# A change to a kernel

A Trainium2 kernel in raw Bass. Each change is traced through the code before it is run; then its result is given, and at the end why.

## The inputs

From the reference program:

~~~python
kernel_name = 'mk_lm_tower_d1_tok_ids1024_r4_fa41df'
~~~

The reference program's inputs, by name, type and shape:

~~~text
x: int32 [16, 256]
L0_tok_emb: float32 [8000, 256]
L0_tok_w_q: float32 [256, 256]
L0_tok_w_k: float32 [256, 256]
L0_tok_w_v: float32 [256, 256]
L0_tok_pos_enc: float32 [512, 256]
L0_attn_ln_w: float32 [256]
L0_attn_ln_b: float32 [256]
L0_attn_in_proj_w: float32 [1288, 256]
L0_attn_conv_w: float32 [768, 4]
L0_attn_conv_b: float32 [768]
L0_attn_dt_bias: float32 [8]
L0_attn_A_log: float32 [8]
L0_attn_D: float32 [8]
L0_attn_norm_w: float32 [512]
L0_attn_out_proj_w: float32 [256, 512]
L0_ffn_w_router: float32 [256, 8]
L0_ffn_w1: float32 [8, 256, 1024]
L0_ffn_w2: float32 [8, 1024, 256]
L0_ffn_bias: float32 [1, 1, 256]
~~~

## The kernel

This version passes the check below. Parts that the changes do not touch are left out, as marked.

~~~python
import concourse.bass as bass
from concourse import mybir
from contextlib import ExitStack
F32 = mybir.dt.float32
F32R = mybir.dt.float32r
BF16 = mybir.dt.bfloat16
I32 = mybir.dt.int32
U32 = mybir.dt.uint32
ALU = mybir.AluOpType
ACT = mybir.ActivationFunctionType
AX = mybir.AxisListType
P = 128
# ... lines 13 to 24 left out
    def now(self, r, p, step=None):
        step = self.steps if step is None else step
        return r.value(2 * self.steps, self.credit - 2 * self.steps + p * self.steps + step)
# ... lines 28 to 35 left out
    def now(self, r, p):
        return r.value(self.per_turn, self.credit)
# ... lines 38 to 40 left out
class Chain:
# ... lines 42 to 48 left out
    def wait(self, count=None):
# ... lines 50 to 54 left out
    def close(self):
        assert self.count == self.links, self.count
# ... lines 57 to 69 left out
def lm_block(nc, tokens, emb, w_qT, w_kT, w_v, pos_encT, ln_w, ln_b, in_wT, conv_w, conv_b, dt_bias, A_log,
# ... lines 71 to 98 left out
    with ExitStack() as ctx:
# ... lines 100 to 155 left out
        def shared(later, *sooner):
            with ExitStack() as own:
                one = [sb(f"{later[0]}{p}", later[1], later[2], own) for p in range(2)]
# ... lines 159 to 198 left out
        first.close()
# ... lines 200 to 217 left out
        second.close()
        bank = [[ctx.enter_context(nc.psum_tensor(f"bank{p}{i}", [P, 512], F32)) for i in range(4)]
# ... lines 220 to 254 left out
        btg_psum = signal("btg_psum"); bs_ready = signal("bs_ready"); gm_ready = signal("gm_ready")
# ... lines 256 to 309 left out
        XS_BANK, YD_BANK, YT_BANK = (2, 1), (1, 0), (3, 1)
# ... lines 311 to 598 left out
            def experts(r, last):
                add_results(r * 2 - 1, 0)
                if last:
                    pool.wait_ge(slot_info, NE)
                    fetch_sums()
                    write_sums()
                else:
                    add_results(r * 2, 1)
            run_experts(g.Fori, experts)
        @block.scalar
        def _(act):
            sc = nc.scalar
            act.wait_ge(s_wqk, 1)
            sc.activation(wqk[:, :, :].rearrange("p k n -> p (k n)"), bank[0][0][:, :], ACT.Copy,
                          scale=float(DM) ** -0.5).then_inc(s_wqk, 1)
            def copy(dst, src, signal_, func=ACT.Copy, **kw):
                sc.activation(dst, src, func, **kw).then_inc(signal_, 1)
            def flat(t):
                return t.rearrange("p a b -> p (a b)")
            def query_side(r, p):
                act.wait_ge(tT_psum[p], tT_psum.now(r, p))
                copy(flat(tT[p][:, :, :]), bank[p][1][:, :], tT_ready[p])
            def score_exps(r, p):
                act.wait_ge(nmax_ready[p], nmax_ready.now(r, p))
                for c in range(KD):
                    ins = sc.activation(probs[p][:, c, :], bank[p][3][:, c * L:(c + 1) * L], ACT.Exp,
                                        bias=nmax[p][:, c:c + 1], accum_out=rsum[p][:, c:c + 1])
                ins.then_inc(probs_ready[p], 1)
            def normed(r, p):
                act.wait_ge(hn_coef[p], hn_coef.now(r, p))
                for c in range(KD):
                    ins = sc.activation(hn[p][:, c, :], bank[p][0][:, c * DM:(c + 1) * DM], ACT.Identity,
                                        scale=lnr[p][:, 1, c:c + 1], bias=shift[p][:, 1, c:c + 1])
                ins.then_inc(hn_ready[p], 1)
            def norm_2(t, p):
                act.wait_ge(nm2_ready[p], nm2_ready.now(t, p))
                act.wait_ge(rows_free[p], rows_free.before(t, p))
                for c in range(KD):
                    ins = sc.activation(rows[p][:, c, 0:DM], h2[p][:, c, :], ACT.Identity,
                                        scale=lr2[p][:, c:c + 1], bias=nm2[p][:, c:c + 1])
                ins.then_inc(v2_ready[p], 1)
            def residuals(r, p):
                act.wait_ge(hu_coef[p], hu_coef.now(r, p))
                for c in range(KD):
                    ins = sc.activation(hu[p][:, c, :], bank[p][0][:, c * DM:(c + 1) * DM], ACT.Identity,
                                        scale=hu_s[p][:, c:c + 1], bias=shift[p][:, 0, c:c + 1])
                ins.then_inc(hu_ready[p], 1)
            def mixer_input(r, p):
                act.wait_ge(hnT_psum[p], hnT_psum.now(r, p))
                for dst in (hT_hi, hT):
                    for k in range(KD):
                        ins = sc.activation(dst[p][:, k, :], bank[p][1][:, k * L:(k + 1) * L], ACT.Identity,
                                            scale=lnw[:, k:k + 1], bias=lnb[:, k:k + 1])
                ins.then_inc(hT_ready[p], 1)
            def dt_exp(r, p):
                act.wait_ge(dty_ready[p], dty_ready.now(r, p))
                copy(flat(dtn[p][:, :, :]), flat(dty[p][:, :, :]), dtn_ready[p], ACT.Abs)
                act.wait_ge(dtn_ready[p], dtn_ready.now(r, p))
                copy(flat(dtw[p][:, :, :]), flat(dtn[p][:, :, :]), dtw_ready[p], ACT.Exp, scale=-1.0)
            def last_tap(r, p, i):
                j = GROUPS[i]
                act.wait_ge(xbc_psum[p], xbc_psum.now(r, p, i + 1))
                for h in range(2):
                    m = 2 * j + h
                    ins = sc.activation(xc[p][:, m, :], bank[p][XBC_BANK[i]][:, h * L:(h + 1) * L], ACT.Identity,
                                        scale=cw[:, m, TAPS - 1:TAPS], bias=cb[:, m:m + 1])
                ins.then_inc(tap_ready[p], 1)
            def silu_conv(r, p, i):
                j = GROUPS[i]
                act.wait_ge(conv_done[p], conv_done.now(r, p, i + 1))
                both = flat(xc[p][:, 2 * j:2 * j + 2, :])
                copy(both, both, xc_ready[p], ACT.Silu)
            def silu_z(r, p, c):
                act.wait_ge(z_psum[p], z_psum.now(r, p, c + 1))
                copy(sz[p][:, c, :], bank[p][Z_BANK[c]][:, :], sz_ready[p], ACT.Silu)
            def state_copy(r, p):
                act.wait_ge(btg_psum[p], btg_psum.now(r, p))
                sc.activation(across[p][:, :], bank[1 - p][3][:, 0:P], ACT.Copy)
                copy(ea[p][:, :], bank[1 - p][3][:, 3 * P:3 * P + NH], bs_ready[p])
            def carry_exp(r, p):
                act.wait_ge(bs_ready[p], bs_ready.now(r, p))
                sc.activation(ea[p][:, :], ea[p][:, :], ACT.Exp)
            def state_inputs(r, p):
                act.wait_ge(btg_psum[p], btg_psum.now(r, p))
                sc.activation(across[p][:, :], bank[p][3][:, 0:P], ACT.Copy)
                copy(ea[p][:, :], bank[p][3][:, 3 * P:3 * P + NH], bs_ready[p], ACT.Exp)
            def decay(r, p, i):
                act.wait_ge(seg_psum[p], seg_psum.now(r, p, i + 1))
                c, half_ = i // 2, i % 2
                copy(seg[p][:, c, 4 * half_:4 * half_ + 4, :].rearrange("p h l -> p (h l)"),
                     bank[p][SEG_BANK[i]][:, :], decay_ready[p], ACT.Exp)
            def end_decay(r, p):
                act.wait_ge(decay_ready[p], decay_ready.now(r, p, 2))
                copy(edec[p][:, :], seg[p][:, 0, :, P - 1], edec_ready[p])
            def decayed_x(r, p):
                act.wait_ge(edec_ready[p], edec_ready.now(r, p))
                act.wait_ge(xdt_ready[p], xdt_ready.now(r, p, 1))
                for h in range(NH):
                    at = slice(h * HD, (h + 1) * HD)
                    ins = sc.activation(xdec[p][:, at], xdt[p][:, 0, at], ACT.Copy, scale=edec[p][:, h:h + 1])
                ins.then_inc(xdec_ready[p], 1)
            def x_rows(r, p, c):
                act.wait_ge(xs_psum[p], xs_psum.now(r, p, c + 1))
                copy(xs[p][:, c, :], bank[p][XS_BANK[c]][:, :], xs_ready[p])
            def square(r, p, c):
                act.wait_ge(y_ready[p], y_ready.now(r, p, c + 1))
                ins = sc.activation(sz[p][:, c, :], y[p][:, c, :], ACT.Square, accum_out=ss[p][:, c:c + 1])
                if c == KD - 1:
                    ins.then_inc(ss_ready[p], 1)
            def squares(r, p):
                act.wait_ge(y_ready[p], y_ready.now(r, p))
                for c in range(KD):
                    square(r, p, c)
            def transposed_y(r, p, c):
                act.wait_ge(yT_psum[p], yT_psum.now(r, p, c + 1))
                copy(flat(yT[p][:, c, :, :]), bank[p][YT_BANK[c]][:, :], yT_ready[p])
            def transposed_rows(t, p):
                act.wait_ge(v2T_psum[p], v2T_psum.now(t, p))
                copy(flat(v2T[p][:, :, :]), bank[p][2][:, :], v2T_ready[p])
            def router_exp(t, p):
                act.wait_ge(lg_ready[p], lg_ready.now(t, p))
                copy(flat(le[p][:, :, :]), flat(lg[p][:, :, :]), le_ready[p], ACT.Exp)
            def half(p, f, b, t, nf, final=False):
                q = 1 - p
                if b and not f:
                    silu_conv(b, q, 0)
                    silu_conv(b, q, 1)
                    silu_z(b, q, 0)
                    silu_z(b, q, 1)
                    silu_conv(b, q, 2)
                    state_copy(b, q)
                    decay(b, q, 0)
                    decay(b, q, 1)
                    end_decay(b, q)
                    decayed_x(b, q)
                    carry_exp(b, q)
                    decay(b, q, 2)
                    decay(b, q, 3)
                    norm_2(t, p)
                    square(b, q, 0)
                    transposed_y(b, q, 0)
                    square(b, q, 1)
                    transposed_rows(t, p)
                    transposed_y(b, q, 1)
                    router_exp(t, p)
                    return
                if b:
                    silu_conv(b, q, 0)
                if f:
                    query_side(f, p)
                if b:
                    silu_conv(b, q, 1)
                    silu_z(b, q, 0)
                    silu_z(b, q, 1)
                    silu_conv(b, q, 2)
                if f:
                    score_exps(f, p)
                if f and not b:
                    act.wait_ge(s_small, 16 * N_SMALL)
                    sc.activation(neg_a[:, :], alog[:, :], ACT.Exp).then_inc(s_nega, 1)
                if b:
                    state_inputs(b, q)
                if t:
                    norm_2(t, p)
                if b:
                    x_rows(b, q, 0)
                    decay(b, q, 0)
# ... lines 766 to 832 left out
        def _(dve):
# ... lines 834 to 856 left out
            def half(p, f, b, t, nf, final=False):
# ... lines 858 to 874 left out
                    front.wait()
                    dve.wait_ge(v_psum[p], v_psum.now(r, p))
                    vc.tensor_tensor(v[p][:, :, :], bank[p][2][:, :].rearrange("p (c d) -> p c d", c=KD),
                                     bc(rinv[p][:, :].unsqueeze(2), [P, KD, DM]), ALU.mult).then_inc(v_ready[p], 1)
                def norm_1(r, p):
                    dve.wait_ge(o_psum[p], o_psum.now(r, p))
                    norm_stats(front, p, bank[p][0][:, :].rearrange("p (c d) -> p c d", c=KD), stats[p], mv[p])
                    vc.tensor_scalar(lnm[p][:, :], mv[p][:, :, 0], -1.0, None, ALU.mult)
                    vc.tensor_scalar(lnv[p][:, 0, :], mv[p][:, :, 1], EPS, None, ALU.add)
                    vc.tensor_scalar(lnv[p][:, 1, :], mv[p][:, :, 1], 1.0 + EPS, EPS * EPS, ALU.mult, ALU.add)\
                        .then_inc(lnv_ready[p], 1)
                def split_hT(r, p):
                    dve.wait_ge(hT_ready[p], hT_ready.now(r, p))
                    vc.tensor_tensor(hT_lo[p][:, :, :], hT[p][:, :, :], hT_hi[p][:, :, :].bitcast(F32), ALU.subtract)\
                        .then_inc(hT_split[p], 1)
                def dt_in(r, p):
                    dve.wait_ge(dt_psum[p], dt_psum.now(r, p))
                    vc.tensor_tensor(dty[p][:, :, :], bank[p][1][:, 0:KD * NH].rearrange("p (c h) -> p c h", c=KD),
                                     bc(dtb[:, :].unsqueeze(1), [P, KD, NH]), ALU.add).then_inc(dty_ready[p], 1)
                def softplus(r, p, n):
                    w, q_, s_, poly = (flat(x_[p][:, :, :]) for x_ in (dtw, dtq, dts, dtp))
                    terms = len(LOG_TERMS)
                    if n == 0:
                        dve.wait_ge(dtw_ready[p], dtw_ready.now(r, p))
                        ins = vc.tensor_scalar(q_, w, 2.0, None, ALU.add)
                    elif n <= terms + 8:
                        front.wait(softplus.last)
                    if n == 1:
                        ins = vc.reciprocal(q_, q_)
                    elif n == 2:
                        ins = vc.tensor_tensor(s_, w, q_, ALU.mult)
                    elif n == 3:
                        ins = vc.tensor_tensor(q_, s_, s_, ALU.mult)
                    elif n == 4:
                        ins = vc.tensor_scalar(poly, q_, LOG_TERMS[0], None, ALU.mult)
                    elif 4 < n < 4 + terms:
                        ins = vc.scalar_tensor_tensor(out=poly, in0=poly, scalar=LOG_TERMS[n - 4], in1=q_,
                                                      op0=ALU.add, op1=ALU.mult)
                    elif n == terms + 4:
                        ins = vc.scalar_tensor_tensor(out=poly, in0=poly, scalar=2.0, in1=s_,
                                                      op0=ALU.add, op1=ALU.mult)
                    elif n == terms + 5:
                        ins = vc.scalar_tensor_tensor(out=flat(dt_[p][:, :, :]), in0=flat(dty[p][:, :, :]), scalar=0.0,
                                                      in1=poly, op0=ALU.max, op1=ALU.add)
                    elif n == terms + 6:
                        ins = vc.tensor_tensor(a_[p][:, :, :], dt_[p][:, :, :], bc(neg_a[:, :].unsqueeze(1), [P, KD, NH]),
                                               ALU.mult)
                    elif n == terms + 7:
                        ins = vc.tensor_copy(a_hi[p][:, :, :], a_[p][:, :, :])
                    elif n == terms + 8:
                        vc.tensor_tensor(a_lo[p][:, :, :], a_[p][:, :, :], a_hi[p][:, :, :].bitcast(F32), ALU.subtract)\
                            .then_inc(a_ready[p], 1)
                    if n < terms + 8:
                        softplus.last = front.mark(ins)
                def conv(r, p, i):
                    j = GROUPS[i]
                    dve.wait_ge(tap_ready[p], tap_ready.now(r, p, i + 1))
                    done = [None, None]
                    for back in range(1, TAPS):
                        for h in range(2):
                            m = 2 * j + h
                            if done[h]:
                                front.wait(done[h])
                            ins = vc.scalar_tensor_tensor(
                                out=xc[p][:, m, back:], in0=bank[p][XBC_BANK[i]][:, h * L:(h + 1) * L - back],
                                scalar=cw[:, m, TAPS - 1 - back:TAPS - back], in1=xc[p][:, m, back:],
                                op0=ALU.mult, op1=ALU.add)
                            if back < TAPS - 1:
                                done[h] = front.mark(ins)
                            elif h == 1:
                                ins.then_inc(conv_done[p], 1)
                            if i < 2:
                                softplus(r, p, 2 * (TAPS - 1) * i + 2 * (back - 1) + h)
                    if i == 1:
                        softplus(r, p, 4 * (TAPS - 1))
                def segment_inputs(r, p, part, a_part):
                    dve.wait_ge(a_ready[p], a_ready.now(r, p))
                    dve.wait_ge(seg_in[p], seg_in.now(r, p, 1))
                    ins = vc.tensor_tensor(part[p][:, 1, :, :], bc(tri[:, :].unsqueeze(1), [P, NH, P]),
                                           bc(a_part[p][:, 1, :].unsqueeze(2).bitcast(F32), [P, NH, P]), ALU.mult)
# ... lines 955 to 961 stand in the diff
                    dve.wait_ge(xs_psum[p], xs_psum.now(r, p, c + 1))
                    vc.tensor_tensor(heads(xdt[p][:, c, :]), heads(bank[(p, 1 - p)[c]][2][:, :]),
                                     bc(dt_[p][:, c, :].unsqueeze(2), [P, NH, HD]), ALU.mult).then_inc(xdt_ready[p], 1)
                def times_dt(r, p, c):
                    dve.wait_ge(xs_ready[p], xs_ready.now(r, p, c + 1))
                    vc.tensor_tensor(heads(xdt[p][:, c, :]), heads(bank[p][XS_BANK[c]][:, :]),
                                     bc(dt_[p][:, c, :].unsqueeze(2), [P, NH, HD]), ALU.mult).then_inc(xdt_ready[p], 1)
                def decay_scores(r, p, c):
                    dve.wait_ge(decay_ready[p], decay_ready.now(r, p, 2 * c + 2))
                    dve.wait_ge(edec_ready[p], edec_ready.now(r, p))
                    dve.wait_ge(gm_ready[p], gm_ready.now(r, p))
                    vc.tensor_tensor(seg[p][:, c, :, :], seg[p][:, c, :, :], bc(gm[p][:, c, :].unsqueeze(1), [P, NH, P]),
                                     ALU.mult).then_inc(m_ready[c][p], 1)
                def gated(r, p, c, last):
                    dve.wait_ge(sz_ready[p], sz_ready.now(r, p, c + 1))
                    back.wait(last)
                    vc.tensor_tensor(y[p][:, c, :], y[p][:, c, :], sz[p][:, c, :], ALU.mult).then_inc(y_ready[p], 1)
                def first_y(r, p):
                    dve.wait_ge(yd_psum[p], yd_psum.now(r, p, 1))
                    dve.wait_ge(skip_ready[p], skip_ready.now(r, p, 1))
                    own = back.mark(vc.tensor_tensor(y[p][:, 0, :], bank[p][YD_BANK[0]][:, :], xs[p][:, 0, :], ALU.add))
                    gated(r, p, 0, own)
                def carried_y(r, p, src):
                    dve.wait_ge(yo_psum[p], yo_psum.now(r, p))
                    carried_y.last = back.mark(vc.tensor_tensor(heads(y[p][:, 1, :]), heads(src[:, :]),
                                                                bc(ea[p][:, :].unsqueeze(2), [P, NH, HD]), ALU.mult))
                def second_y(r, p):
                    back.wait(carried_y.last)
                    dve.wait_ge(skip_ready[p], skip_ready.now(r, p, 2))
                    back.mark(vc.tensor_tensor(y[p][:, 1, :], y[p][:, 1, :], xs[p][:, 1, :], ALU.add))
                    back.wait()
                    dve.wait_ge(yd_psum[p], yd_psum.now(r, p))
                    own = back.mark(vc.tensor_tensor(y[p][:, 1, :], bank[p][YD_BANK[1]][:, :], y[p][:, 1, :], ALU.add))
                    gated(r, p, 1, own)
                def last_y(r, p):
                    dve.wait_ge(yd_psum[p], yd_psum.now(r, p, 1))
                    dve.wait_ge(sz_ready[p], sz_ready.now(r, p))
                    vc.tensor_tensor(y[p][:, 0, :], bank[p][YD_BANK[0]][:, :], sz[p][:, 0, :], ALU.mult)\
                        .then_inc(y_ready[p], 1)
                    carried_y(r, p, bank[1 - p][1])
                    back.wait(carried_y.last)
                    dve.wait_ge(yd_psum[p], yd_psum.now(r, p))
                    own = back.mark(vc.tensor_tensor(y[p][:, 1, :], bank[1 - p][3][:, :], y[p][:, 1, :], ALU.add))
                    gated(r, p, 1, own)
                def mean_square(r, p):
                    dve.wait_ge(ss_ready[p], ss_ready.now(r, p))
                    vc.tensor_scalar(msq[p][:, :], ss[p][:, :], 1.0 / DI, EPS, ALU.mult, ALU.add)\
                        .then_inc(msq_ready[p], 1)
                def residual_sum(r, p, where):
                    dve.wait_ge(out_psum[p], out_psum.now(r, p))
                    dve.wait_ge(rms_ready[p], rms_ready.now(r, p))
                    dve.wait_ge(hu_ready[p], hu_ready.now(r, p))
                    for c in range(KD):
                        ins = vc.scalar_tensor_tensor(out=h2[p][:, c, :], in0=bank[where][0][:, c * DM:(c + 1) * DM],
# ... lines 1016 to 1028 stand in the diff
                def router_in(t, p):
                    dve.wait_ge(logit_psum[p], logit_psum.now(t, p))
                    logits = bank[p][3][:, 0:KD * NE].rearrange("p (c e) -> p c e", c=KD)
                    routing.mark(vc.tensor_reduce(lmax[p][:, :], logits, AX.X, ALU.max, negate=True))
                    routing.wait()
                    vc.tensor_tensor(lg[p][:, :, :], logits, bc(lmax[p][:, :].unsqueeze(2), [P, KD, NE]), ALU.add)\
                        .then_inc(lg_ready[p], 1)
                def router_top(t, p):
                    dve.wait_ge(le_ready[p], le_ready.now(t, p))
                    summed = routing.mark(vc.tensor_reduce(lsum[p][:, :], le[p][:, :, :], AX.X, ALU.add))
                    for c in range(KD):
                        last = routing.mark(vc.max(top[p][:, c, :], le[p][:, c, :]))
                    routing.wait(summed)
                    routing.mark(vc.reciprocal(linv[p][:, :], lsum[p][:, :]))
                    hold(dve, routing.sem, routing.value(last))
                    for c in range(KD):
                        routing.mark(vc.max_index(topi[p][:, c, :], top[p][:, c, :], le[p][:, c, :]))
                    routing.wait()
                    routing.mark(vc.tensor_copy(topf[p][:, :, :], topi[p][:, :, 0:2]))
                    routing.wait()
                    routing.mark(vc.tensor_tensor(oh[p][:, :, :, :].rearrange("p c k e -> p (c k) e"),
                                             bc(e_iota[:, :].unsqueeze(1), [P, 2 * KD, NE]),
                                             bc(flat(topf[p][:, :, :]).unsqueeze(2), [P, 2 * KD, NE]), ALU.is_equal))
                    routing.wait()
                    vc.tensor_tensor(ohs[p][:, :, :], oh[p][:, :, 0, :], oh[p][:, :, 1, :], ALU.add)\
                        .then_inc(ohs_ready[p], 1)
                def slots_of(t, p):
                    dve.wait_ge(pos_psum[p], pos_psum.now(t, p))
                    dve.wait_ge(slot_ready[p], slot_ready.before(t, p))
                    vc.tensor_tensor(ohp[p][:, :, :, :], oh[p][:, :, :, :],
                                     bc(bank[p][3][:, CHOICES:CHOICES + KD * NE].rearrange("p (c e) -> p c e", c=KD)
                                        .unsqueeze(2), [P, KD, 2, NE]), ALU.mult).then_inc(pos_taken[p], 1)
                    dve.wait_ge(pos_taken[p], pos_taken.now(t, p))
                    summed = routing.mark(vc.tensor_reduce(
                        offs[p][:, :], ohp[p][:, :, :, :].rearrange("p c k e -> p (c k) e"), AX.X, ALU.add))
                    routing.wait(summed)
                    vc.scalar_tensor_tensor(out=sl[p][:, :], in0=flat(topf[p][:, :, :]), scalar=float(CAP),
                                            in1=offs[p][:, :], op0=ALU.mult, op1=ALU.add)
                    kept = routing.mark(vc.tensor_scalar(valid[p][:, :], offs[p][:, :], float(CAP), None, ALU.is_lt))
                    routing.wait(kept)
                    placed = routing.mark(vc.scalar_tensor_tensor(out=sl[p][:, :], in0=sl[p][:, :],
                                                                  scalar=-float(NSLOT), in1=valid[p][:, :],
                                                                  op0=ALU.add, op1=ALU.mult))
                    routing.wait(placed)
                    vc.tensor_scalar(slot[p][:, :], sl[p][:, :], float(NSLOT), None, ALU.add).then_inc(slot_ready[p], 1)
                def describe_rows(t, p):
                    dve.wait_ge(tok_next[1 - p], tok_next.now(t, 1 - p))
                    dve.wait_ge(ohs_ready[p], ohs_ready.now(t, p))
                    vc.tensor_copy(rows[p][:, :, C_TOK].bitcast(I32), tok_iota[:, :])
                    vc.tensor_copy(rows[p][:, :, C_E0], topf[p][:, :, 0])
                    vc.tensor_tensor(rows[p][:, :, C_W0:C_W0 + 2], top[p][:, :, 0:2],
                                     bc(linv[p][:, :].unsqueeze(2), [P, KD, 2]), ALU.mult).then_inc(row_info[p], 1)
                def with_bias(r, p):
                    dve.wait_ge(hb_stored[p], hb_stored.before(r, p))
                    vc.tensor_tensor(hb[p][:, :, :], h2[p][:, :, :], bc(bias_b[:, :].unsqueeze(1), [P, KD, DM]),
                                     ALU.add).then_inc(hb_ready[p], 1)
                def count_choices(p):
                    for c in range(KD):
                        routing.mark(vc.tensor_tensor(oh_sum[:, :], oh_sum[:, :], ohs[p][:, c, :], ALU.add))
                        routing.wait()
                q = 1 - p
                if b and not f:
                    residual(t, p, p)
                    mask_scores(b, q, p)
                    segment_inputs(b, q, seg_hi, a_hi)
                    times_dt_early(b, q, 0)
                    segment_inputs(b, q, seg_lo, a_lo)
                    decay_scores(b, q, 0)
                    times_dt_early(b, q, 1)
                    decay_scores(b, q, 1)
                    last_y(b, q)
                    mean_square(b, q)
                    residual_sum(b, q, p)
                    router_in(t, p)
                    residual_norm(b, q)
                    router_top(t, p)
                    slots_of(t, p)
                    count_choices(p)
                    routing.close()
                    return
                if f:
# ... lines 1110 to 1115 stand in the diff
                    times_dt(b, q, 0)
                    decay_scores(b, q, 0)
                if f:
                    norm_1(f, p)
                if f and not b:
                    dve.wait_ge(s_small, 16 * N_SMALL)
                    dve.wait_ge(s_nega, 1)
                    prep.mark(vc.tensor_scalar(neg_a[:, :], neg_a[:, :], -1.0, None, ALU.mult))
                    prep.wait()
                if t:
                    router_in(t, p)
                if b:
                    times_dt(b, q, 1)
                if b:
                    decay_scores(b, q, 1)
                if b:
                    carried_y(b, q, bank[q][3])
                    first_y(b, q)
                if f:
                    split_hT(f, p)
                if t:
                    router_top(t, p)
                if b:
                    second_y(b, q)
                if f:
                    dt_in(f, p)
                if not f:
                    describe_rows(t, p)
                if t:
                    slots_of(t, p)
                if not f:
                    with_bias(t, p)
                if nf:
                    embedded(nf, q)
                if f:
                    conv(f, p, 0)
                if t:
                    count_choices(p)
                if f:
                    conv(f, p, 1)
                if b:
                    mean_square(b, q)
# ... lines 1158 to 1164 stand in the diff
                    back.close()
                if t:
                    routing.close()
            run_batches(vc.Fori, half, PAIRS)
            dve.wait_ge(part_done, 1)
            dve.sem_inc(xe_split, 1)
            dve.sem_inc(hlo_ready, 2)
            dve.sem_inc(ye_ready, 2)
            dve.sem_inc(x_half, 2)
            prep.mark(vc.memset(e_now[:, :], 0.0))
            prep.wait()
            for m in range(CHUNKS // 2):
                dve.wait_ge(w_high, m + 1)
                at = slice(m * CHUNK, (m + 1) * CHUNK)
                ins = vc.tensor_tensor(w_lo[0][:, 0, at], w_raw[:, 0, at], w_hi[0][:, 0, at].bitcast(F32), ALU.subtract)
            ins.then_inc(w1_split, 1)
            def low_weights(n, q, w, done):
                dve.wait_ge(w_high, n * CHUNKS + (w - 1) * (CHUNKS // 2))
                vc.tensor_tensor(w_lo[q][:, w, :], w_raw[:, w, :], w_hi[q][:, w, :].bitcast(F32), ALU.subtract)\
                    .then_inc(done, 1)
            def experts(r, last):
                def slot_infos(e, q):
                    ch = Chain(dve, moe_chain_sem, MOE_LINKS, e, q)
                    for loaded in xe_loaded:
                        dve.wait_ge(loaded[q], loaded.now(e, q))
                    dve.wait_ge(expert_added, e.value(2, q - 1))
                    vc.tensor_tensor(wd[q][:, :], xe[q][:, :, C_W0], xe[q][:, :, C_W0 + 1], ALU.subtract)
                    ch.mark(vc.tensor_scalar(is_first[q][:, :], xe[q][:, :, C_E0], e_now[:, :], None, ALU.is_equal))
                    ch.wait()
                    ch.mark(vc.tensor_tensor(wd[q][:, :], wd[q][:, :], is_first[q][:, :], ALU.mult))
                    ch.wait()
                    vc.tensor_tensor(w_slot[q][:, :], wd[q][:, :], xe[q][:, :, C_W0 + 1], ALU.add)
                    vc.tensor_scalar(e_now[:, :], e_now[:, :], 1.0, None, ALU.add)
                    ch.mark(vc.scalar_tensor_tensor(out=unfilled[q][:, :], in0=xe[q][:, :, C_TOK].bitcast(I32),
                                                    scalar=float(T), in1=spare_row[:, :], op0=ALU.is_ge, op1=ALU.mult))
                    ch.wait()
                    ch.mark(vc.tensor_tensor(tok_slot[q][:, :], xe[q][:, :, C_TOK].bitcast(I32), unfilled[q][:, :],
                                             ALU.add))
                    hold(dve, ch.sem, ch.value(ch.count))
                    dve.sem_inc(slot_info, 1)
                    ch.close()
                def split_x(g):
                    dve.wait_ge(xeT_psum, r * (2 * NG) + (g + 1 - 2 * NG))
                    for k in range(KD):
                        vc.tensor_copy(xe_hi[g % 2][:, k, :], x_bank[k][:, :]).then_inc(x_half, 1)
                    for k in range(KD):
                        dve.wait_ge(x_half, r * (2 * NG * KD) + (g * KD + k + 1 - 2 * NG * KD))
                        ins = vc.tensor_tensor(xe_lo[g % 2][:, k, :], x_bank[k][:, :], xe_hi[g % 2][:, k, :].bitcast(F32),
                                               ALU.subtract)
                    ins.then_inc(xe_split, 1)
                def split_h(g):
                    for m in range(KF):
                        i = KF * g + m
                        dve.wait_ge(hhi_ready, r * PER_TURN + (H_BANKS + i + 1 - PER_TURN))
                        vc.tensor_tensor(h_lo[:, m, :], hf[m % 2][:, :], h_hi[:, m, :].bitcast(F32), ALU.subtract)\
                            .then_inc(hlo_ready, 1)
                def weigh(g):
                    q, half = g // NG, g % NG
                    for n in range(2 if last and g == 2 * NG - 2 else 4):
                        if half == NG - 1 and n >= 2 and not (last and q):
                            low_weights(r * 2 + q, 1 - q, n - 2, (w1_split, w2_split)[n - 2])
                        j = 4 * half + n
                        if last and g == 2 * NG - 1 and n == 0:
                            dve.wait_ge(fetched[1], 16 * (JS // 2))
                        dve.wait_ge(y_psum, r * (2 * JS) + (Y0 + 4 * g + n + 1 - 2 * JS))
                        if last and g == 2 * NG - 1:
                            ins = vc.scalar_tensor_tensor(out=ye[q][:, j, :], in0=y_bank[n % 2][:, 0:DM],
                                                          scalar=w_slot[q][:, j:j + 1], in1=base[:, j, :],
                                                          op0=ALU.mult, op1=ALU.add)
                        else:
                            ins = vc.tensor_scalar(ye[q][:, j, :], y_bank[n % 2][:, 0:DM], w_slot[q][:, j:j + 1], None,
                                                   ALU.mult)
                        ins.then_inc(ye_ready, 1)
                if last is None:
                    for k in range(KD):
                        dve.wait_ge(first_high, k + 1)
                        ins = vc.tensor_tensor(xe_lo[0][:, k, :], x_bank[k][:, :], xe_hi[0][:, k, :].bitcast(F32),
                                               ALU.subtract)
                    ins.then_inc(xe_split, 1)
                    slot_infos(Turn(1), 0)
# ... lines 1245 to 1263 left out
        def _(pe):
# ... lines 1265 to 1284 left out
            def half(p, f, b, t, nf, final=False):
# ... lines 1286 to 1354 left out
                def state_inputs(r, p, where):
                    pe.wait_ge(xc_ready[p], xc_ready.now(r, p, 1))
                    if where == p:
                        pe.wait_ge(conv_done[p], conv_done.now(r, p, 3))
                    pe.wait_ge(a_ready[p], a_ready.now(r, p))
                    te.matmul(bank[where][3][:, 0:P], xc[p][:, KI, 0:P], xc[p][:, KI + 1, P:2 * P], start=True, stop=True)
                    for c in range(KD):
                        te.matmul(bank[where][3][:, (c + 1) * P:(c + 2) * P], xc[p][:, KI, c * P:(c + 1) * P],
                                  xc[p][:, KI + 1, c * P:(c + 1) * P], start=True, stop=True)
                    te.matmul(bank[where][3][:, 3 * P:3 * P + NH], tri[:, :], a_[p][:, 1, :], start=True, stop=True)\
                        .then_inc(btg_psum[p], 1)
                def segment_sums(r, p, i):
                    c, half = i // 2, i % 2
                    pe.wait_ge(seg_in[p], seg_in.now(r, p, c + 1))
                    if i == 1:
                        pe.wait_ge(conv_done[p], conv_done.now(r, p, 3))
                        pe.wait_ge(bs_ready[p], bs_ready.now(r, p))
                        pe.wait_ge(gm_ready[p], gm_ready.now(r, p))
# ... lines 1373 to 1383 left out
                def x_to_rows(r, p, c, where=None):
# ... lines 1385 to 1387 left out
                    elif where is None:
                        pe.wait_ge(decay_ready[p], decay_ready.now(r, p, 1))
                    transposes(p if where is None else where, XS_BANK[c] if where is None else 2, [xc[p][:, m, c * P:(c + 1) * P] for m in range(KI)])\
                        .then_inc(xs_psum[p], 1)
                def across_chunks(r, p, dst):
                    pe.wait_ge(decay_ready[p], decay_ready.now(r, p, 2))
                    pe.wait_ge(bs_ready[p], bs_ready.now(r, p))
# ... lines 1395 to 1406 left out
                def skips(r, p, c):
                    if c == 0:
                        pe.wait_ge(decay_ready[p], decay_ready.now(r, p, 1))
                    else:
                        pe.wait_ge(s_diag, 1)
                        pe.wait_ge(bs_ready[p], bs_ready.now(r, p))
                        pe.wait_ge(gm_ready[p], gm_ready.now(r, p))
# ... lines 1414 to 1427 left out
                def project_rows(r, p, c, where, ks=range(KI)):
                    pe.wait_ge(w_out_ready, 1)
                    pe.wait_ge(yT_ready[p], yT_ready.now(r, p, c + 1))
                    for k in ks:
                        ins = te.matmul(bank[where][0][:, c * DM:(c + 1) * DM], yT[p][:, c, k, :], w_out[:, k, :],
# ... lines 1433 to 1667 left out
~~~

## The check

Each version is built for the chip and then run in the instruction-level simulator with its race detector on. The run must end, and the outputs must be finite and agree with the reference within bounds. A version can fail by a data race, a semaphore race, a deadlock, NaN or inf, wrong values, a read of memory that it has not written, or a refusal by the build. The simulator fills memory that was never written with NaN and refuses most reads of bytes that still belong to an earlier tile. The race detector takes semaphore waits and drains, with what follows from them, as order. Queue order serves between TensorE's matmuls and transposes, except in the row-tile case below; on another engine it does not order a compute instruction's write after an earlier compute instruction's read, whatever the distance. It also counts as data races, when nothing orders them, two engines on one PSUM bank and 32-partition quadrant, reads included; two matmuls from different row tiles of one tiling mode into one bank and quadrant; and two Pool instructions in which different Q7 cores both read or both write the same 16 partitions, the cores being counted from each operand's start partition. A wait on an engine's compute instruction covers its earlier compute instructions. Most reads of SBUF or PSUM bytes last written under another tensor's name are refused, padding included.

## Change 1, to the kernel above

~~~diff
--- before.py
+++ after.py
@@ -955,7 +955,7 @@
                     if part is seg_lo:
                         ins.then_inc(seg_in[p], 1)
                 def mask_scores(r, p, where):
-                    dve.wait_ge(bs_ready[p], bs_ready.now(r, p))
+                    dve.wait_ge(btg_psum[p], btg_psum.now(r, p))
                     vc.tensor_tensor(gm[p][:, :, :], bank[where][3][:, P:3 * P].rearrange("p (c l) -> p c l", c=KD),
                                      bc(tri[:, :].unsqueeze(1), [P, KD, P]), ALU.mult).then_inc(gm_ready[p], 1)
                 def times_dt_early(r, p, c):
@@ -1016,13 +1016,17 @@
                                                       scalar=rms[p][:, c:c + 1], in1=hu[p][:, c, :],
                                                       op0=ALU.mult, op1=ALU.add)
                     ins.then_inc(h2_ready[p], 1)
-                def residual_norm(r, p):
+                def residual_stats(r, p):
                     own = Chain(dve, residual_chain, RESIDUAL_LINKS, r, p)
                     hold(dve, h2_ready[p], h2_ready.now(r, p))
                     norm_stats(own, p, h2[p], stats2[p], mv2[p])
+                    own.close()
+                def residual_moments(r, p):
                     vc.tensor_scalar(lm2[p][:, :], mv2[p][:, :, 0], -1.0, None, ALU.mult)
                     vc.tensor_scalar(lv2[p][:, :], mv2[p][:, :, 1], EPS, None, ALU.add).then_inc(lv2_ready[p], 1)
-                    own.close()
+                def residual_norm(r, p):
+                    residual_stats(r, p)
+                    residual_moments(r, p)
                 def residual(r, p, where):
                     residual_sum(r, p, where)
                     residual_norm(r, p)
@@ -1110,6 +1114,8 @@
                     query_max(f, p)
                 if b:
                     mask_scores(b, q, q)
+                if f and t:
+                    residual_moments(t, p)
                 if f:
                     scale_v(f, p)
                 if b:
@@ -1158,7 +1164,8 @@
                 if f:
                     conv(f, p, 2)
                 if b and nf:
-                    residual(b, q, q)
+                    residual_sum(b, q, q)
+                    residual_stats(b, q)
                 if f:
                     front.close()
                 if b:
~~~

### Trace

1. The hunks in order.
 - Hunk 1: `mask_scores` replaces its wait on `bs_ready` by one on `btg_psum`. It reads `bank[where][3][:, P:3 * P]` and writes `gm`.
 - Hunk 2: `residual_norm` is split into `residual_stats` (hold on `h2_ready`, `norm_stats` into `mv2`, `own.close()`) and `residual_moments` (`lm2`, `lv2`, `lv2_ready`).
 - Hunk 3: `if f and t: residual_moments(t, p)` after `mask_scores(b, q, q)`.
 - Hunk 4: the tail under `if b and nf` calls `residual_sum(b, q, q)` and `residual_stats(b, q)` only.

2. Hunk 1, who touches bank 3. PE `state_inputs` writes columns 0:P, P:3P and 3P:3P+NH of `bank[where][3]`, and its last matmul carries `.then_inc(btg_psum[p], 1)`. ACT `state_inputs(r, p)` waits for `btg_psum[p]`, then copies `bank[p][3][:, 0:P]` to `across` and takes Exp of `bank[p][3][:, 3 * P:3 * P + NH]`, incrementing `bs_ready[p]` on the last. DVE now also waits for `btg_psum[p]` only and reads P:3P of the same bank. The 512 fp32 columns are one 2 KiB bank, and all 128 partitions are read by both.

3. Question: is PE's write to bank 3 complete before the DVE read? `btg_psum` sits on the last of the four matmul groups, and TensorE matmuls complete in order. The data is valid, so values are safe.

4. Question: do the ACT reads and the DVE read have any order? The old wait on `bs_ready` put DVE after both ACT reads. Take a middle half with p=0, q=1, and f, b, t set.
 - DVE: `query_max(f, 0)`, `mask_scores(b, 1, 1)`, reading `bank[1][3]`.
 - ACT: `score_exps(f, 0)`, which waits for `nmax_ready[0]`, then `state_inputs(b, 1)`, reading `bank[1][3]`.

 ACT after DVE? ACT's only wait between is `btg_psum[1]`, set by PE after `xc_ready`, `conv_done` and `a_ready`. The printed waits name no `gm_ready`, the only signal `mask_scores` gives.

 DVE after ACT? The ACT reads follow the wait on this half's `nmax_ready` in ACT's queue. `query_max` is DVE's side of that exchange (its body is left out, but it must precede those reads), and `mask_scores` follows it directly with only `btg_psum`. Nothing later than ACT's `score_exps` is awaited. The pair is therefore released by one event and unordered.

5. Does disjointness of columns help? The Trainium skill's page "PSUM — Partial Sum Buffer" says that two engines on one bank and quadrant collide even at disjoint columns, ScalarE read against VectorE read included. The check counts reads too. Columns 0:128 against 128:384 give no protection, so this is a bank conflict.

6. The drain half, `b and not f`, with q = 1-p. ACT `state_copy(b, q)` reads `bank[1 - q][3]`, which is `bank[p][3]`; DVE `mask_scores(b, q, p)` reads `bank[p][3]`. Both wait for `btg_psum[q]`. DVE's preceding `residual(t, p, p)` waits for `out_psum`, `rms_ready`, `hu_ready` of the older batch t, none of which follows ACT's `state_copy(b, q)`. The same conflict appears here.

7. Later users of bank 3. PE `segment_sums` at i=1 and `skips` at c=1 wait for both `bs_ready` and `gm_ready`, so later writes there still follow both readers. This suspicion closes with those lines; only reader against reader is left open.

8. Hunks 2 to 4, pairing. A half with b and nf runs stats for slot q; the next half has f=nf, t=b, p'=q, so `if f and t` runs `residual_moments(t, p')` on the same `mv2` slot. A half with f, b and not nf runs neither for slot q; the next is `b and not f`, whose `residual(t, p, p)` still reaches both parts through `residual_norm`. Each batch gets one `lv2_ready` increment.

9. Can `mv2` be stale or overwritten? Its writes now lie even farther ahead of the moments, and slot p is next written by `residual_stats` for another batch, a later half on the opposite q. No new value fault shows. Could the later `lv2_ready` close a cycle? ACT's `norm_2(t, p)` comes after `score_exps` and `state_inputs`, which do not need the moments, so the printed ACT order is fine. The Pool lines consuming `lv2_ready` are left out, so its order stays undecided.

10. Weighing: the residual split looks sound as printed, apart from the unseen Pool side. The unordered ACT and DVE reads of one bank occur in every half that has b, whatever the schedule. The forecast is a data race, a PSUM bank conflict between `mask_scores` and ACT's `state_inputs`.

Verdict before the run: it fails with a data race (chance of passing: 4 in 100).

### Result

The version failed with a data race.

~~~text
PsumBankConflict: PSUM bank conflict (core 0): Activation READ(bank03) and the earlier DVE READ(bank03) both use PSUM bank 3, partitions 0-31, and nothing orders them: the earlier instruction is DVE instruction #52 and engine Activation is only synchronized with DVE instructions through #51.
Prior Instruction I-2002 : DVE TensorTensor wait:S[btg_psum]>=1 out=[dt.float32@gm0_set:[[256, 128], [1, 256]]] in=[dt.float32@bank03_set+128:[[512, 128], [1, 256]], dt.float32@tri_set:[[128, 128], [0, 2], [1, 128]]] op=AluOpType.mult  update:S[gm_ready]++1
Current Instruction I-1044 : ACT Activation wait:S[btg_psum]>=1 out=[dt.float32@across0_set:[[128, 128], [1, 128]]] in=[dt.float32@bank03_set:[[512, 128], [1, 128]], 0, 1, 0] func=ActivationFunctionType.Copy 
~~~

## Trying a fix

Step 4 found it: DVE I-2002 (#52, `mask_scores`) and Activation I-1044 (`state_inputs`) share only `btg_psum`; Activation knows DVE through #51. Step 6 names the drain-half twin. Restoring the `bs_ready` wait orders both halves; making ACT await `gm_ready` needs two edits and a new dependency.

~~~diff
--- before.py
+++ after.py
@@ -956,5 +956,5 @@
                         ins.then_inc(seg_in[p], 1)
                 def mask_scores(r, p, where):
-                    dve.wait_ge(btg_psum[p], btg_psum.now(r, p))
+                    dve.wait_ge(bs_ready[p], bs_ready.now(r, p))
                     vc.tensor_tensor(gm[p][:, :, :], bank[where][3][:, P:3 * P].rearrange("p (c l) -> p c l", c=KD),
                                      bc(tri[:, :].unsqueeze(1), [P, KD, P]), ALU.mult).then_inc(gm_ready[p], 1)
~~~

`bs_ready` is raised by the last ACT read of bank 3 in both `state_inputs` and `state_copy`, so its wait covers the earlier ACT read and PE's matmuls too. No count changes. The moved `residual_moments` stays, with one `lv2_ready` increment per batch. What remains is the left-out Pool order: a Pool wait on `lv2_ready` ahead of work that the masked scores need would deadlock. That seems unlikely. Chance of passing: 85 in 100.

The patched version passed the check.

The run confirms in the simulator, the patched version not having been run on a chip, that the `bs_ready` wait cures the fault and that the residual split passes beside it. Hunk 1 is given up whole: the mask product again waits for both ACT reads and cannot run ahead of them. The patched version is the kernel before the change with hunks 2 to 4 alone, so its run does test the residual split by itself. The forecast's "seems unlikely" guessed at left-out Pool lines; no deadlock came.

## Why change 1 failed

The rule comes from the check and from the Trainium skill's PSUM page: two engines that may be on one bank and quadrant at the same time can collide, reads included, whatever the columns. A signal from the producer orders each reader after the write, but not one reader after the other.

Before the change, `dve.wait_ge(bs_ready[p], ...)` kept DVE behind ACT's second read of the bank. A chip can be harmed as well when the two reads overlap in time: the PSUM page measured overlapping ScalarE and VectorE reads of one bank raising `PSUM_COLLISION`, mostly with wrong data.

The trace in hindsight. Steps 4 and 5 decided it, and both hold. The message settles the steady-half pair.

The drain pair of step 6 was not reported by any run. It rests on printed waits, though PE lines are left out, and the patched version orders it with the same `bs_ready` wait, which `state_copy` raises on its last bank read. Step 4 leaned on the unseen body of `query_max`, and step 8 took the batch rotation from left-out lines. Step 9's doubt about the consumer of `lv2_ready` is settled for the simulator, since the patched version keeps the residual split and passes.

To carry over. When a wait is moved from a sibling reader's signal to the producer's, check whether the old wait also kept two engines' reads of one PSUM bank apart, in the steady half and in the drain half, even at disjoint columns.
